# A change to a kernel

A Trainium2 kernel in raw Bass. Each change is traced through the code before it is run; then its result is given, and at the end why.

## The inputs

From the reference program:

~~~python
kernel_name = 'mk_perceiver_d1_seqx_r8_88a35f'
~~~

The reference program's inputs, by name, type and shape:

~~~text
x: float32 [16, 64, 256]
ctx_2048: float32 [16, 128, 256]
itok_BxS_0_1023: int32 [16, 64]
L0_xattn_W_kvc: float32 [256, 64]
L0_xattn_W_dq: float32 [256, 96]
L0_xattn_W_uq: float32 [96, 2048]
L0_xattn_W_qr: float32 [96, 1024]
L0_xattn_W_uk: float32 [64, 2048]
L0_xattn_W_kr: float32 [64, 64]
L0_xattn_W_uv: float32 [64, 2048]
L0_xattn_W_o: float32 [2048, 256]
L0_attn_W_qkv: float32 [768, 256]
L0_attn_b_qkv: float32 [768]
L0_attn_W_out: float32 [256, 256]
L0_attn_b_out: float32 [256]
L0_ffn_router_w: float32 [256, 64]
L0_ffn_router_bias: float32 [64]
L0_ffn_wg: float32 [64, 256, 64]
L0_ffn_wu: float32 [64, 256, 64]
L0_ffn_wd: float32 [64, 64, 256]
L0_ffn_swg: float32 [2, 256, 256]
L0_ffn_swu: float32 [2, 256, 256]
L0_ffn_swd: float32 [2, 256, 256]
~~~

## The kernel

This version passes the check below. Parts that the changes do not touch are left out, as marked.

~~~python
from contextlib import ExitStack
import concourse.bass as bass
from concourse import mybir
ALU = mybir.AluOpType
ACT = mybir.ActivationFunctionType
F32 = mybir.dt.float32
BF16 = mybir.dt.bfloat16
I32 = mybir.dt.int32
U32 = mybir.dt.uint32
AX = mybir.AxisListType
P = 128
NB, LQ, D = 16, 64, 256
LK = 128
N = NB * LQ
NT = N // P
BT = P // LQ
DC = D // P
H, HD = 16, 128
KVC, QC, R = 64, 96, 64
# ... lines 20 to 22 left out
HPAIR = H // 2
SD = D // H
ASCALE = float(SD ** -0.5)
NEG = -1e30
EPS = 1e-5
E, F, TOPK = 64, 64, 4
NSH, HS = 2, 256
CAP = P
SLOTS = N * TOPK
NBLK = (SLOTS + E * (CAP - 1)) // CAP
QB = 4
QBUF = 4
NQ = -(-NBLK // (QB * QBUF)) * QBUF
# ... lines 36 to 50 stand in the diff
    with stack:
        def sb(name, shape, dt=F32):
            return stack.enter_context(nc.sbuf_tensor(name, shape, dt))
        def sem(name):
            return stack.enter_context(nc.semaphore(name))
        x_sb = sb("x_sb", [P, NT, D])
        ctx_sb = sb("ctx_sb", [P, BT, D])
# ... lines 58 to 66 left out
        bv_sb = sb("bv_sb", [P, D])
        bout_sb = sb("bout_sb", [P, D])
        rw_sb = sb("rw_sb", [P, DC, E])
        rb_sb = sb("rb_sb", [P, E])
# ... lines 71 to 76 left out
        big = sb("big", [P, 8192 + H * HD])
        flat_g = big[:, 0:8192]
# ... lines 79 to 87 left out
        uvo_sb = sb("uvo_sb", [P, H // 4, 2, D])
        w_qkvT = sb("w_qkvT", [P, DC, 3 * D])
        w_outT = sb("w_outT", [P, 2, D])
        neg_mask = sb("neg_mask", [P, NT, LK], BF16)
        key_iota = sb("key_iota", [P, LK])
# ... lines 93 to 102 stand in the diff
        qcT = sb("qcT", [QC, P])
        KK = sb("KK", [P, BT, LK])
        kr_a = sb("kr_a", [P, BT * LK])
        kr_b = sb("kr_b", [P, BT * LK])
# ... lines 107 to 110 left out
        xp = sb("xp", [P, BT, HPAIR, LK])
# ... lines 112 to 114 left out
        an = sb("an", [P, D])
# ... lines 116 to 119 left out
        qbd = sb("qbd", [P, BT, DC, P // SD, LQ])
        a_max = sb("a_max", [P, BT, HPAIR])
        a_rec = sb("a_rec", [P, BT, HPAIR])
        ap = sb("ap", [P, HPAIR, BT, LQ])
        apT = sb("apT", [P, HPAIR, P])
        aON = sb("aON", [P, BT, HPAIR, SD])
# ... lines 126 to 139 stand in the diff
        hidT = sb("hidT", [P, 2, 512])
        GW = 512 * DC
        shared = big[:, 0:3 * GW]
# ... lines 143 to 145 left out
        slot_f = sb("slot_f", [P, TOPK, NT])
        slot_u = sb("slot_u", [P, TOPK, NT], U32)
        gate_j = sb("gate_j", [P, TOPK, NT])
        cnt_i = sb("cnt_i", [P, 2, E], I32)
        cnt_f = sb("cnt_f", [P, 3, E])
# ... lines 151 to 153 left out
        w_blk = big[:, 3 * GW:3 * GW + QBUF * QB * WROW].rearrange("p (k j n) -> p k j n", k=QBUF, j=QB)
# ... lines 155 to 158 left out
        chosen_b = sb("chosen_b", [P, NT, E], BF16)
        ZW = 2048
        zeros = big[:, 3 * GW:3 * GW + ZW]
        x_blk = [QT_flat[:, 1024:2048], xpT_flat[:, 0:1024], xpT_flat[:, 1024:2048],
                 ON[:, :, :, :].rearrange("p a b c -> p (a b c)")]
# ... lines 164 to 180 stand in the diff
        got = [sem(f"got{k}") for k in range(GB)]
        ld_x, ld_ctx, ld_w1, ld_w2, ld_small, ld_late, st_out = (sem(n) for n in (
            "ld_x", "ld_ctx", "ld_w1", "ld_w2", "ld_small", "ld_late", "st_out"))
        zeroed, consts, masks, mask_step = (sem(n) for n in ("zeroed", "consts", "masks", "mask_step"))
        su_pe, su_ev = sem("su_pe"), sem("su_ev")
        names = """x_stat x_aggr x_veps x_rstd x_norm x_nT_pe x_nT x_ctxT_pe x_ctxT x_kvT_pe x_kvT
            x_qcT_pe x_qcT x_kr_pe x_krb x_kr x_kvn_pe x_kvn x_q_pe x_q x_qr_pe x_sin0 x_sin1 x_qn0 x_qn1 x_qt_pe0 x_qt_pe1 x_qt_pe2 x_qt_pe3 x_qt0 x_qt1 x_qt2 x_qt3
            x_s0_pe x_s1_pe x_mx0 x_mx1 x_sub0 x_sub1 x_exp0 x_exp1
            x_pl0_pe x_ph0_pe x_pl1_pe x_ph1_pe x_pl0 x_ph0 x_pl1 x_ph1
            x_o0_pe x_o1_pe x_rec0 x_rec1 x_on0 x_on1 x_ot0_pe x_ot1_pe x_ot0 x_ot1 x_y_pe x_res
# ... lines 191 to 197 stand in the diff
        def done(eng, name, t):
            if isinstance(t, int) and t < 0:
                return
            eng.wait_ge(S[name], t + 1)
        ZEROS = NBLK * CAP * D // P // ZW
        def g_not_first(g):
            return not isinstance(g, int) or g >= QBUF
# ... lines 205 to 212 left out
        def form_uvo(g):
            bk = bank(5 + g % 3)
            return ([(bk[(j // 2) * KVC:(j // 2 + 1) * KVC, (j % 2) * D:(j % 2 + 1) * D],
                      st_kuvT[:, 1, 4 * g + j, :], w_o_sb[:, 4 * g + j, :]) for j in range(4)],
# ... lines 217 to 235 stand in the diff
            for g in range(QBUF):
                step(g, g, 0)
            with eng.Fori(1, NQ // QBUF - 1) as i:
                for k in range(QBUF):
                    step(QBUF * i + k, k, i)
            for g in range(NQ - QBUF, NQ):
                step(g, g % QBUF, g // QBUF)
        def shared_hidden(eng, ops, u):
# ... lines 244 to 247 left out
            ops.tensor_tensor(hid[:, k, :], silu[:, k, :], bank(2 + k), ALU.mult).then_inc(S["f_hid"], 1)
        def shared_result(eng, ops, u):
            done(eng, "f_y_pe", u)
            done(eng, "f_acc", u - 1)
            ops.tensor_tensor(x_sb[:, u, :], x_sb[:, u, :], bank(6)[:, 0:D],
                              ALU.add).then_inc(S["f_acc"], 1)
        @block.sync
        def _(sp):
            sp.dma_start(ctx_sb[:, :, :], ctxr[0]).then_inc(ld_ctx, 16)
            sp.dma_start(st_uqT, w_uqT).then_inc(ld_w1, 16)
            sp.dma_start(st_kuvT[:, 0, :, :], w_ukuvT[:, 0, :, :]).then_inc(ld_w1, 16)
            sp.dma_start(w_qr_sb[:, :], w_qr).then_inc(ld_w1, 16)
            sp.dma_start(st_kuvT[:, 1, :, :], w_ukuvT[:, 1, :, :]).then_inc(ld_late, 16)
            sp.dma_start(w_o_sb, w_o.rearrange("(h p) d -> p h d", p=HD)).then_inc(ld_late, 16)
            sp.dma_start(w_qkvT[:, :, :], w_qkv_T).then_inc(ld_late, 16)
            sp.dma_start(w_outT[:, :, :], w_out_T).then_inc(ld_late, 16)
            sp.dma_start(bqk_sb[:, :], b_qk).then_inc(ld_late, 16)
            sp.dma_start(bv_sb[:, :], b_v.rearrange("(o d) -> o d", o=1).to_broadcast([P, D])).then_inc(ld_late, 16)
            sp.dma_start(bout_sb[:, :], b_out.rearrange("(o d) -> o d", o=1).to_broadcast([P, D])).then_inc(ld_late, 16)
            sp.dma_start(x_sb[:, 1:, :], xr[:, 1:, :]).then_inc(ld_late, 16)
            sp.dma_start(rb_sb[:, :], router_b.rearrange("(o e) -> o e", o=1).to_broadcast([P, E])).then_inc(ld_r, 16)
            sp.dma_start(rw_sb[:, :, :], router_w.rearrange("(p c) e -> p c e", c=DC)).then_inc(ld_r, 16)
            with sp.Fori(1, NT) as t:
                done(sp, "x_ctxT_pe", t - 1)
                sp.dma_start(ctx_sb[:, :, :], ctxr[t]).then_inc(ld_ctx, 16)
            sp.wait_ge(su_ev, SETUP)
            gate, up, down = halves(shared)
            for dst, src in ((gate, swg), (up, swu)):
                sp.dma_start(dst.rearrange("p (s n) -> p s n", s=NSH),
                             src.rearrange("s (p c) h -> p s (c h)", c=DC)).then_inc(ld_shared, 16)
            sp.dma_start(down, swd.rearrange("s (n p) d -> p (s n) d", p=P)).then_inc(ld_shared, 16)
            sp.wait_ge(su_ev, SETUP + 1)
            xs_flat = xs.rearrange("(p r) d -> p (r d)", p=P)
            for n in range(ZEROS):
                sp.dma_start(xs_flat[:, n * ZW:(n + 1) * ZW], zeros).then_inc(zero_done, 16)
            picks = [sp.alloc_register(f"expert{j}") for j in range(QB)]
            def load_tokens(g, k):
                if g_not_first(g):
                    done(sp, "q_xT_pe", g - QBUF)
                sp.dma_start(x_blk[k].rearrange("p (j d) -> p j d", j=QB),
                             xs.rearrange("(g j p) d -> g p j d", j=QB, p=P)[g]).then_inc(ld_tok[k], 16)
# ... lines 289 to 294 stand in the diff
                    sp.dma_start(w_blk[:, k, j, :], w_exp[bass.ds(e, 1), :, :].rearrange("o p n -> p (o n)")).then_inc(ld_exp[k], 16)
                if not (isinstance(g, int) and g == NQ - 1):
                    if isinstance(g, int) and g == 0:
                        sp.wait_ge(scattered, 16 * TOPK * NT)
                        load_tokens(0, 0)
                    load_tokens(g + 1, (k + 1) % QBUF)
            sp.wait_ge(zero_done, 16 * ZEROS)
            sp.wait_ge(eid_ready, 1)
            run_quads(sp, load_quad)
            for t in range(NT):
                done(sp, "combined", TOPK * t + TOPK - 1)
                sp.dma_start(outr[:, t, :], x_sb[:, t, :]).then_inc(st_out, 16)
            sp.wait_ge(st_out, 16 * NT)
        @block.gpsimd
        def _(pool):
# ... lines 310 to 314 left out
            g.memset(half_neg[:, :], -0.5).then_inc(zeroed, 1)
# ... lines 316 to 319 left out
            g.iota(e_iota[:, :], pattern=[[1, E]], base=0, channel_multiplier=0,
# ... lines 321 to 343 left out
            def x_rstd(t):
                done(pool, "x_veps", t)
                g.tensor_tensor(rstd[:, 0, 1:2], rstd[:, 0, 0:1], half_neg[:, :], ALU.pow).then_inc(S["x_rstd"], 1)
            def x_qn(t):
                done(pool, "x_sin0", t)
                hh = H // 2
                g.tensor_tensor(QN[:, 0:hh, KVC:], QN[:, 0:hh, KVC:], rt_b[:, 0:hh, :], ALU.add).then_inc(S["x_qn0"], 1)
            def a_rstd(t):
                done(pool, "a_veps", t)
                g.tensor_tensor(rstd[:, 1, 1:2], rstd[:, 1, 0:1], half_neg[:, :], ALU.pow).then_inc(S["a_rstd"], 1)
            def a_qbd(t):
                done(pool, "a_q", t)
                done(pool, "a_s_pe", t - 1)
                for b in range(BT):
                    for c in range(DC):
                        last = g.tensor_tensor(
                            qbd[:, b, c, :, :],
                            qT[:, c, b * LQ:(b + 1) * LQ].unsqueeze(1).to_broadcast([P, P // SD, LQ]),
                            head_of[:, :].unsqueeze(2).to_broadcast([P, P // SD, LQ]), ALU.mult)
                        last.then_inc(S["a_qbd"], 1)
            def a_resb(t):
                done(pool, "x_res", t)
                done(pool, "a_stat", t)
                done(pool, "a_norm", t)
# ... lines 368 to 380 stand in the diff
                        out=xs, out_offset=bass.IndirectOffsetOnAxis(ap=slot_u[:, j, t:t + 1], axis=0),
                        in_=x3[:, t, :], in_offset=None).then_inc(scattered, 16)
            def store_quad(gq, k, _):
# ... lines 384 to 389 left out
            for n in range(TOPK * NT):
                t, j = divmod(n, TOPK)
# ... lines 392 to 396 left out
        def _(dve):
            v = nc.vector
            def turned_key_weights():
                dve.wait_ge(ld_w2, 48)
                v.tensor_scalar(w_kr_rot[:, 0:HALF], w_kr_sb[:, HALF:R], -1.0, None, ALU.mult).then_inc(masks, 1)
                v.tensor_copy(w_kr_rot[:, HALF:R], w_kr_sb[:, 0:HALF]).then_inc(masks, 1)
            def band_masks():
# ... lines 404 to 407 left out
                dist = xp[:, 0, :, :].rearrange("p h k -> p (h k)").rearrange("p (t k) -> p t k", t=NT)
                dist2 = rt_b[:, :, :].rearrange("p h r -> p (h r)").rearrange("p (t k) -> p t k", t=NT)
                v.tensor_tensor(dist, key_iota[:, :].unsqueeze(1).to_broadcast([P, NT, LK]),
                                seg_f[:, :].unsqueeze(2).to_broadcast([P, NT, LK]), ALU.subtract).then_inc(masks, 1)
                dve.wait_ge(masks, 4)
                v.tensor_scalar(dist2, dist, 0.0, NEG, ALU.is_gt, ALU.mult).then_inc(masks, 1)
                v.tensor_scalar(dist, dist, float(-LOOKBACK), NEG, ALU.is_lt, ALU.mult).then_inc(masks, 1)
                dve.wait_ge(masks, 6)
                v.tensor_tensor(neg_mask[:, :, :], dist, dist2, ALU.add).then_inc(masks, 1)
                dve.wait_ge(masks, 7)
            def keep(n, formed):
                _, dst, src = formed
                dve.wait_ge(su_pe, n + 1)
                v.tensor_copy(dst, src).then_inc(su_ev, 1)
            def s_uvo(g):
                keep(4 + g, form_uvo(g))
                if g == 3:
                    v.memset(zeros, 0.0).then_inc(su_ev, 1)
            def norm_stats(t, k, pre, before):
                if before:
                    done(dve, before, t)
                elif isinstance(t, int):
                    dve.wait_ge(*((ld_x, 16) if t == 0 else (ld_late, 16 * LATE)))
                v.memset(held[:, :], 0.0)
                v.bn_stats(stats[:, k, :], x_sb[:, t, :]).then_inc(S[pre + "_stat"], 1)
                done(dve, pre + "_stat", t)
                v.memset(held[:, :], 0.0)
                v.bn_aggr(mv[:, k, :], stats[:, k, :]).then_inc(S[pre + "_aggr"], 1)
                done(dve, pre + "_aggr", t)
                v.tensor_scalar(rstd[:, k, 0:1], mv[:, k, 1:2], EPS, None, ALU.add).then_inc(S[pre + "_veps"], 1)
            def norm_apply(t, k, pre, dst, reader):
                done(dve, pre + "_rstd", t)
                done(dve, reader, t - 1)
                v.tensor_scalar(dst[:, :], x_sb[:, t, :], mv[:, k, 0:1], rstd[:, k, 1:2],
                                ALU.subtract, ALU.mult).then_inc(S[pre + "_norm"], 1)
# ... lines 443 to 455 left out
            def x_kr(t):
# ... lines 457 to 460 left out
                v.tensor_tensor(kr_b[KVC:P, :], bank(0)[KVC:P, BT * LK:2 * BT * LK], rope_k_sb[KVC:P, 1, :], ALU.mult).then_inc(S["x_krb"], 1)
                done(dve, "x_krb", t)
                done(dve, "x_s1_pe", t - 1)
                v.tensor_tensor(KK[KVC:P, :, :], kr_a[KVC:P, :].rearrange("p (b k) -> p b k", b=BT),
                                kr_b[KVC:P, :].rearrange("p (b k) -> p b k", b=BT), ALU.add).then_inc(S["x_kr"], 1)
# ... lines 466 to 469 left out
            def x_rope(t):
# ... lines 471 to 473 left out
                for n, b in enumerate((4, 0)):
                    src = bank(b).rearrange("p (h r) -> p h r", h=hh)
# ... lines 476 to 484 left out
                v.tensor_tensor(QN[:, hh:, KVC:], QN[:, hh:, KVC:], rt_b[:, hh:, :], ALU.add).then_inc(S["x_qn1"], 1)
            def x_soft(t, b):
                s = ps[:, 2 * b:2 * b + 2, :].rearrange("p a (h k) -> p (a h) k", k=LK)
                done(dve, f"x_s{b}_pe", t)
                v.tensor_reduce(x_max[:, b, :], s, AX.X, ALU.max).then_inc(S[f"x_mx{b}"], 1)
                done(dve, f"x_mx{b}", t)
                done(dve, f"x_ph{b}_pe", t - 1)
                v.tensor_tensor(xp[:, b, :, :], s, x_max[:, b, :].unsqueeze(2).to_broadcast([P, HPAIR, LK]),
                                ALU.subtract).then_inc(S[f"x_sub{b}"], 1)
# ... lines 494 to 497 left out
            def x_on(t, b):
                banks = ((1, 4), (3, 0))[b]
                done(dve, f"x_o{b}_pe", t)
                for n, k in enumerate(banks):
                    o = bank(k)[:, 0:4 * (KVC + 1)].rearrange("p (h c) -> p h c", h=4)
                    v.reciprocal(x_rec[:, b, 4 * n:4 * n + 4], o[:, :, KVC]).then_inc(S[f"x_rec{b}"], 1)
                dve.wait_ge(S[f"x_rec{b}"], 2 * t + 2)
                done(dve, f"x_ot{b}_pe", t - 1)
                for n, k in enumerate(banks):
                    o = bank(k)[:, 0:4 * (KVC + 1)].rearrange("p (h c) -> p h c", h=4)
                    last = v.tensor_tensor(ON[:, b, 4 * n:4 * n + 4, :], o[:, :, 0:KVC],
                                           x_rec[:, b, 4 * n:4 * n + 4].unsqueeze(2).to_broadcast([P, 4, KVC]), ALU.mult)
                last.then_inc(S[f"x_on{b}"], 1)
            def x_res(t):
                done(dve, "x_y_pe", t)
                done(dve, "x_norm", t)
                v.tensor_tensor(x_sb[:, t, :], x_sb[:, t, :], bank(4)[:, 0:D], ALU.add).then_inc(S["x_res"], 1)
# ... lines 515 to 522 left out
            def a_v(t):
                done(dve, "a_v_pe", t)
                done(dve, "a_o_pe", t - 1)
                v.tensor_tensor(v_nat[:, :, 0:2 * SD], bank(7)[:, 0:D].rearrange("p (h d) -> p h d", h=HPAIR),
                                bv_sb[:, :].rearrange("p (h d) -> p h d", h=HPAIR), ALU.add).then_inc(S["a_v"], 1)
            def a_soft(t):
                s = ps[:, 5:7, :].rearrange("p b (h k) -> p b h k", k=LQ)
                done(dve, "a_s_pe", t)
                v.tensor_reduce(a_max[:, :, :], s, AX.X, ALU.max).then_inc(S["a_mx"], 1)
                done(dve, "a_mx", t)
                done(dve, "a_ph_pe", t - 1)
                for b in range(BT):
                    last = v.tensor_tensor(ap[:, :, b, :], s[:, b, :, :],
                                           a_max[:, b, :].unsqueeze(2).to_broadcast([P, HPAIR, LQ]), ALU.subtract)
                last.then_inc(S["a_sub"], 1)
            def a_on(t):
# ... lines 539 to 544 left out
                for par in range(2):
                    rows = slice(LQ * par, LQ * par + LQ)
                    last = v.tensor_tensor(
                        aON[rows, :, :, :], o[rows, :, :, SD * par:SD * par + SD],
                        a_rec[rows, :, :].unsqueeze(3).to_broadcast([LQ, BT, HPAIR, SD]), ALU.mult)
                last.then_inc(S["a_on"], 1)
            def a_res(t):
# ... lines 552 to 557 stand in the diff
                ("x", 6): x_kr, ("a", 3): a_v, ("x", 8): x_rope, ("a", 4.5): a_soft,
# ... lines 559 to 572 stand in the diff
                ins.then_inc(route, 1)
# ... lines 574 to 596 stand in the diff
            link(v.tensor_copy(cnt_i[:, 0, :], bank(5)[:, 0:E]))
            link(v.tensor_scalar(cnt_i[:, 1, :], cnt_i[:, 0, :], CAP - 1, None, ALU.add))
            link(v.tensor_scalar(cnt_i[:, 0, :], cnt_i[:, 1, :], CAP.bit_length() - 1, None, ALU.logical_shift_right))
            link(v.tensor_copy(cnt_f[:, 2, :], cnt_i[:, 0, :]))
            link(v.tensor_copy(cnt_f[:, 0, :], cnt_i[:, 0, :]))
            src, step = 0, 1
            while step < E:
                dst = 1 - src
                v.tensor_copy(cnt_f[:, dst, 0:step], cnt_f[:, src, 0:step]).then_inc(route, 1)
                steps[0] += 1
                link(v.tensor_tensor(cnt_f[:, dst, step:], cnt_f[:, src, step:], cnt_f[:, src, 0:E - step], ALU.add))
                src, step = dst, 2 * step
            ends = cnt_f[:, src, :]
            firsts = cnt_f[:, 1 - src, :]
            link(v.tensor_tensor(firsts, ends, cnt_f[:, 2, :], ALU.subtract))
            link(v.tensor_scalar(cnt_f[:, 2, :], ends, part_iota[:, 0:1], None, ALU.is_le))
            link(v.tensor_reduce(eid_col[:, :], cnt_f[:, 2, :], AX.X, ALU.add))
            link(v.tensor_scalar(eid_col[:, :], eid_col[:, :], float(E - 1), None, ALU.min))
            link(v.tensor_scalar(firsts, firsts, float(CAP), None, ALU.mult))
            assert steps[0] == EID_STEPS, steps
# ... lines 617 to 640 stand in the diff
                up = bank(2).rearrange("p (j w f) -> p j w f", j=QB, w=2)[:, :, 1, :]
                v.tensor_tensor(hid_q, sil_q.unsqueeze(2).to_broadcast([P, QB, 2, F]),
                                up.unsqueeze(2).to_broadcast([P, QB, 2, F]), ALU.mult).then_inc(S["q_hid"], 1)
                if not (isinstance(g, int) and g < 1):
# ... lines 645 to 656 left out
            for n in range(TOPK * NT):
                t, j = divmod(n, TOPK)
                dve.wait_ge(got[n % GB], 16 * (n // GB + 1))
                done(dve, "combined", n - 1)
                v.scalar_tensor_tensor(x_sb[:, t, :], y_got[:, n % GB, :], gate_j[:, j, t:t + 1], x_sb[:, t, :],
                                       ALU.mult, ALU.add).then_inc(S["combined"], 1)
        @block.scalar
        def _(act):
            s = nc.scalar
            for dst, src, s_ld in (
                    (x_sb[:, 0, :], xr[:, 0, :], ld_x),
# ... lines 668 to 671 left out
                act.dma_start(dst, src).then_inc(s_ld, 16)
            def x_ctxT(t):
                done(act, "x_ctxT_pe", t)
                done(act, "x_kvT_pe", t - 1)
                s.copy(ctxT[:, :, :, :], bank(0).rearrange("p (c b k) -> p c b k", c=DC, b=BT)).then_inc(S["x_ctxT"], 1)
            def x_kvT(t):
                done(act, "x_kvT_pe", t)
                done(act, "x_s1_pe", t - 1)
                s.copy(KK[0:KVC, :, :], bank(2)[0:KVC, 0:BT * LK].rearrange("p (b k) -> p b k", b=BT)).then_inc(S["x_kvT"], 1)
            def x_kvn(t):
# ... lines 682 to 685 left out
                s.copy(kv_nat[:, :, 0:KVC], bank(1)[:, 0:BT * KVC].rearrange("p (b c) -> p b c", b=BT)).then_inc(S["x_kvn"], 1)
            def x_q(t):
                done(act, "x_q_pe", t)
                done(act, "x_qt_pe3", t - 1)
                s.copy(QN[:, :, 0:KVC], ps[:, 2:4, :].rearrange("p a (h c) -> p (a h) c", c=KVC)).then_inc(S["x_q"], 1)
# ... lines 691 to 697 left out
            def x_exp(t, b):
                done(act, f"x_sub{b}", t)
                s.activation(xp[:, b, :, :], xp[:, b, :, :], ACT.Exp, scale=XSCALE).then_inc(S[f"x_exp{b}"], 1)
            def x_pl(t, b):
                done(act, f"x_pl{b}_pe", t)
                done(act, f"x_o{b}_pe", t - 1)
                s.copy(xpT[:, b, 0:4, :], bank((4, 0)[b]).rearrange("p (h n) -> p h n", h=4)).then_inc(S[f"x_pl{b}"], 1)
            def x_ot(t, b):
                done(act, f"x_ot{b}_pe", t)
                done(act, "x_y_pe", t - 1)
                s.copy(OT[:, :, :, b, :], bank((1, 2)[b]).rearrange("p (k r q) -> p k r q", k=H // 4, r=2)).then_inc(S[f"x_ot{b}"], 1)
            def a_qk(t):
                done(act, "a_qk_pe", t)
                if not isinstance(t, int) or t > 0:
# ... lines 712 to 720 left out
            def a_exp(t):
                done(act, "a_sub", t)
                s.activation(ap[:, :, :, :], ap[:, :, :, :], ACT.Exp, scale=ASCALE).then_inc(S["a_exp"], 1)
            def a_pl(t):
                done(act, "a_pl_pe", t)
                done(act, "a_o_pe", t - 1)
                s.copy(apT[:, 0:4, :], bank(7).rearrange("p (h n) -> p h n", h=4)).then_inc(S["a_pl"], 1)
                done(act, "a_ph_pe", t)
                s.copy(apT[:, 4:8, :], bank(5).rearrange("p (h n) -> p h n", h=4)).then_inc(S["a_ph"], 1)
            def a_ot(t):
# ... lines 731 to 747 stand in the diff
                s.copy(hidT[:, u % 2, :], bank(4)).then_inc(S["f_hT"], 1)
            for u in range(NT):
                done(act, "f_gu_pe", u)
                done(act, "f_hid", u - 2)
# ... lines 752 to 757 stand in the diff
                done(act, "q_up_pe", g - 1)
                s.copy(xT_q.rearrange("p (a n) -> p a n", a=2), ps[:, 0:2, :]).then_inc(S["q_xT"], 1)
            def quad(g, k, i):
# ... lines 761 to 764 left out
                if not (isinstance(g, int) and g == NQ - 1):
# ... lines 766 to 769 left out
        def _(pe):
            m = nc.tensor
            pe.wait_ge(consts, 11)
            def tr(dst, src):
                return m.transpose(dst, src, ident[0:src.shape[0], 0:src.shape[0]])
# ... lines 775 to 778 left out
            def s_uvo(g):
                if g == 0:
                    pe.wait_ge(ld_late, 16 * LATE)
                    pe.wait_ge(su_ev, 4)
                if g == 3:
                    pe.wait_ge(su_ev, 5)
# ... lines 785 to 825 left out
            def x_q(t):
                done(pe, "x_qcT", t)
                if isinstance(t, int) and t == 0:
# ... lines 829 to 831 left out
                    pe.wait_ge(su_ev, 4)
# ... lines 833 to 868 left out
            def x_p(t, b):
                done(pe, f"x_exp{b}", t)
                if b == 1:
                    done(pe, "x_ph0", t)
                lo, hi = ((4, 0), (0, 2))[b]
                for name, k, p0 in ((f"x_pl{b}_pe", lo, 0), (f"x_ph{b}_pe", hi, 4)):
                    for h in range(4):
                        last = tr(bank(k)[:, h * P:(h + 1) * P], xp[:, b, p0 + h, :])
                    last.then_inc(S[name], 1)
            def x_o(t, b):
                done(pe, f"x_pl{b}", t)
                done(pe, f"x_ph{b}", t)
                w = KVC + 1
                for n, k in enumerate(((1, 4), (3, 0))[b]):
                    for h in range(4):
                        last = m.matmul(bank(k)[:, h * w:(h + 1) * w], xpT[:, b, 4 * n + h, :], kv_nat[:, b, :],
                                        start=True, stop=True)
                last.then_inc(S[f"x_o{b}_pe"], 1)
            def x_ot(t, b):
                done(pe, f"x_on{b}", t)
                for k in range(H // 4):
                    last = tr(bank((1, 2)[b])[:, k * P:(k + 1) * P], ON[:, b, 2 * k:2 * k + 2, :])
                last.then_inc(S[f"x_ot{b}_pe"], 1)
            def x_y(t):
                done(pe, "x_ot0", t)
                done(pe, "x_ot1", t)
                if isinstance(t, int) and t == 0:
                    pe.wait_ge(su_ev, SETUP)
# ... lines 897 to 907 left out
            def a_qk(t):
                done(pe, "a_nT", t)
                done(pe, "a_res", t - 1)
# ... lines 911 to 915 left out
            def a_v(t):
                done(pe, "a_on", t - 1)
                for c in range(DC):
                    last = m.matmul(bank(7)[:, 0:D], anT[:, c, :], w_qkvT[:, c, 2 * D:3 * D],
                                    start=(c == 0), stop=(c == DC - 1))
                last.then_inc(S["a_v_pe"], 1)
            def a_s(t):
                pe.wait_ge(S["a_qbd"], 4 * t + 4)
                done(pe, "a_k", t)
                for b in range(BT):
                    for p in range(HPAIR):
                        c, h = divmod(2 * p, P // SD)
                        m.matmul(bank(5 + b)[:, p * LQ:(p + 1) * LQ], qbd[:, b, c, h:h + 2, :],
                                 kT[:, c, b * LQ:(b + 1) * LQ], start=(p == 0), stop=False,
                                 skip_group_check=True)
                    last = m.matmul(bank(5 + b), pick[:, b, :, :],
                                    causal[:, b, :].unsqueeze(1).to_broadcast([P, HPAIR, LQ]),
                                    start=False, stop=True, skip_group_check=True)
                last.then_inc(S["a_s_pe"], 1)
# ... lines 935 to 940 stand in the diff
                    last.then_inc(S[name], 1)
            def a_o(t):
                done(pe, "a_pl", t)
# ... lines 944 to 951 left out
            def a_ot(t):
                done(pe, "a_on", t)
                for b in range(BT):
                    last = tr(bank(5)[:, b * P:(b + 1) * P], aON[:, b, :, :])
                last.then_inc(S["a_ot_pe"], 1)
            def a_y(t):
                done(pe, "a_ot", t)
                for par in range(2):
# ... lines 960 to 988 stand in the diff
                done(pe, "f_silu", u - 2)
                done(pe, "f_hid", u - 2)
                gate, up, _ = halves(shared)
                for w, b in ((gate, k), (up, 2 + k)):
                    w = w.rearrange("p (s c n) -> p c s n", s=NSH, c=DC)
                    for c in range(DC):
                        last = m.matmul(bank(b), xT[:, c, u, :], w[:, c, :, :], start=(c == 0), stop=(c == DC - 1))
                last.then_inc(S["f_gu_pe"], 1)
            def down_products(u):
# ... lines 998 to 1001 left out
                for n in range(4):
                    last = m.matmul(bank(6)[:, 0:D], hidT[:, k, n * P:(n + 1) * P], down[:, n, :],
                                    start=(n == 0), stop=(n == 3))
                last.then_inc(S["f_y_pe"], 1)
            def turn_hidden(u):
                done(pe, "f_hid", u)
                done(pe, "f_hT", u - 1)
                for n in range(4):
# ... lines 1010 to 1016 stand in the diff
                    m.matmul(bank(7)[:, (t + 1) * E:], ones_b[:, :],
                             chosen_b[:, t, :].unsqueeze(1).to_broadcast([P, later, E]),
                             start=False, stop=(t == NT - 2), skip_group_check=True)
                for t in range(NT):
                    last = m.matmul(bank(5)[:, 0:E], ones_b[:, :], chosen_b[:, t, :],
                                    start=(t == 0), stop=(t == NT - 1))
                last.then_inc(rank_pe, 1)
            for u in range(NT):
# ... lines 1025 to 1027 left out
                if u == EID_AT:
                    pe.wait_ge(route, EID_STEPS)
                    m.matmul(bank(5)[0:1, 0:P], eid_col[:, :], ident[:, :], start=True, stop=True).then_inc(eid_pe, 1)
# ... lines 1031 to 1037 left out
            def turn_tokens(g, k, i):
                pe.wait_ge(ld_tok[k], 16 * (i + 1))
                done(pe, "q_xT", g - 1)
                for j in range(QB):
                    tokens = x_blk[k][:, j * D:(j + 1) * D].rearrange("p (n c) -> p c n", c=DC)
# ... lines 1043 to 1080 left out
            pe.wait_ge(eid_ready, 1)
# ... lines 1082 to 1094 left out
def expert_rows(wg, wu, wd):
    import numpy as np
    ins = np.concatenate([wg.reshape(E, P, DC, F), wu.reshape(E, P, DC, F)], axis=3).reshape(E, P, 2 * DC * F)
# ... lines 1098 to 1135 left out
~~~

## The check

Each version is built for the chip and then run in the instruction-level simulator with its race detector on. The run must end, and the outputs must be finite and agree with the reference within bounds. A version can fail by a data race, a semaphore race, a deadlock, NaN or inf, wrong values, a read of memory that it has not written, or a refusal by the build. The simulator fills memory that was never written with NaN and refuses most reads of bytes that still belong to an earlier tile.

## Change 1, to the kernel above

~~~diff
--- before.py
+++ after.py
@@ -36,15 +36,18 @@
 NBLK = NQ * QB
 WROW = 2 * DC * F + D // 2
 GB = 4
-CHOSEN_STEPS = 4 + 2 * NT + 1 + TOPK + 4
-EID_STEPS = CHOSEN_STEPS + 5 + 2 * (E.bit_length() - 1) + 5
+EID_STEPS = 5 + 2 * (E.bit_length() - 1) + 5
+SUB_STEPS = EID_STEPS + 1 + 2 * TOPK + 2
+GATE_STEPS = SUB_STEPS + 4 + 2 * TOPK
 RANKS_AT, EID_AT = 1, 3
 LATE = 8
 LEAD = 2
-ORDER = [("x", 1), ("y", 18), ("x", 2), ("a", 0), ("x", 3), ("x", 4), ("a", 0.5), ("x", 5), ("x", 6),
-         ("x", 7), ("a", 1), ("x", 8), ("a", 2), ("s", 0), ("a", 3), ("x", 9), ("s", 1), ("x", 10),
-         ("s", 2), ("x", 11), ("a", 4), ("x", 12), ("s", 3), ("a", 4.5), ("x", 12.5), ("x", 14),
-         ("x", 13), ("a", 4.7), ("a", 5), ("x", 16), ("x", 15), ("a", 6), ("x", 17), ("a", 7), ("a", 8)]
+ORDER = [("x", 1), ("b", 1), ("y", 18), ("b", 2), ("x", 2), ("a", 0), ("x", 3), ("x", 4), ("a", 0.5),
+         ("b", 3), ("x", 5), ("x", 6), ("x", 7), ("a", 1), ("x", 8), ("a", 2), ("s", 0), ("a", 3),
+         ("x", 9), ("s", 1), ("x", 10), ("b", 4), ("s", 2), ("x", 11), ("a", 4), ("x", 12), ("b", 5),
+         ("s", 3), ("a", 4.5), ("x", 12.5), ("x", 14), ("b", 6), ("x", 13), ("a", 4.7), ("a", 5),
+         ("x", 16), ("x", 15), ("a", 6), ("x", 17), ("b", 7)]
+PICKS = 11
 def build(nc, x, ctx, seg, w_kvc, w_dq, w_uqT, w_qr, w_ukuvT, w_kr, w_o, w_qkv_T, b_qk, b_v,
           w_out_T, b_out, router_w, router_b, w_exp, swg, swu, swd, rope_k, rope_q, out, xs, ys):
     stack = ExitStack()
@@ -93,10 +96,12 @@
         seg_f = sb("seg_f", [P, NT])
         e_iota = sb("e_iota", [P, E])
         half_neg = sb("half_neg", [P, 1])
-        stats = sb("stats", [P, 2, 6])
+        stats = sb("stats", [P, 3, 6])
         held = sb("held", [P, 1])
-        mv = sb("mv", [P, 2, 2])
-        rstd = sb("rstd", [P, 2, 2])
+        mv = sb("mv", [P, 3, 2])
+        rstd = sb("rstd", [P, 3, 2])
+        rn = sb("rn", [P, D])
+        rnT = sb("rnT", [P, DC, P])
         xn = sb("xn", [P, D])
         xnT = sb("xnT", [P, DC, P])
         ctxT = sb("ctxT", [P, DC, BT, LK])
@@ -126,14 +131,14 @@
         aOT = sb("aOT", [P, 2, BT, LQ])
         xT = sb("xT", [P, DC, NT, P])
         logit = sb("logit", [P, NT, E])
-        biased = sb("biased", [P, NT, E])
+        biased = sb("biased", [P, E])
         comb = sb("comb", [P, NT, E])
         chosen = sb("chosen", [P, NT, E])
         picked = sb("picked", [P, NT, E])
         slot_of = sb("slot_of", [P, NT, E])
-        top_v = sb("top_v", [P, NT, 8])
-        top_i = sb("top_i", [P, NT, 8], U32)
-        top_f = sb("top_f", [P, NT, 8])
+        top_v = sb("top_v", [P, 8])
+        top_i = sb("top_i", [P, 8], U32)
+        top_f = sb("top_f", [P, 8])
         row_s = sb("row_s", [P, 3, NT])
         silu = sb("silu", [P, 2, 512])
         hid = sb("hid", [P, 2, 512])
@@ -164,17 +169,16 @@
         y_blk = [QN_flat[:, 0:1024], QN_flat[:, 1024:2048], QT_flat[:, 0:1024],
                  OT[:, :, :, :, :].rearrange("p a b c d -> p (a b c d)")]
         xT_q = rt_b[:, :, :].rearrange("p h r -> p (h r)")
-        x3 = xp[:, :, :, :].rearrange("p a b c -> p (a b c)").rearrange("p (t d) -> p t d", t=NT)
-        is_all = qbd[:, :, :, :, :].rearrange("p a b c d -> p (a b c d)").rearrange(
-            "p (j t e) -> p j t e", j=TOPK, t=NT)
+        x3 = big[:, 5120:5120 + NT * D].rearrange("p (t d) -> p t d", t=NT)
+        is_all = big[:, 7168:7168 + NT * TOPK * E].rearrange("p (t j e) -> p t j e", j=TOPK, t=NT)
         y_got = uvo_sb[:, :, :, :].rearrange("p a b c -> p (a b c)")[:, 0:GB * D].rearrange("p (k d) -> p k d", k=GB)
         ps = stack.enter_context(nc.psum_tensor("ps", [P, 8, 512], F32))
         def bank(b):
             return ps[:, b, :]
         ld_r = sem("ld_r")
         ld_shared, zero_done, scattered = (sem(n) for n in ("ld_shared", "zero_done", "scattered"))
-        route, route_ex, rank_pe, eid_pe, slots_ready, eid_ready = (sem(n) for n in (
-            "route", "route_ex", "rank_pe", "eid_pe", "slots_ready", "eid_ready"))
+        route, route_ex, rank_pe, eid_pe, slots_ready, eid_ready, chosen_ready = (sem(n) for n in (
+            "route", "route_ex", "rank_pe", "eid_pe", "slots_ready", "eid_ready", "chosen_ready"))
         ld_tok = [sem(f"ld_tok{k}") for k in range(QBUF)]
         ld_exp = [sem(f"ld_exp{k}") for k in range(QBUF)]
         st_y = [sem(f"st_y{k}") for k in range(QBUF)]
@@ -191,7 +195,7 @@
             a_stat a_aggr a_veps a_rstd a_norm a_nT_pe a_nT a_qk_pe a_q a_k a_qbd a_v_pe a_v
             a_s_pe a_mx a_sub a_exp a_pl_pe a_ph_pe a_pl a_ph a_o_pe a_rec a_on a_ot_pe a_ot
             a_y_pe a_res a_resb
-            r_stat r_aggr r_veps r_rstd r_norm r_T_pe r_T r_l_pe""".split()
+            r_pick r_rstd r_keep r_T_pe r_T r_l_pe""".split()
         names += ["f_gu_pe", "f_silu", "f_hid", "f_hT_pe", "f_hT", "f_y_pe", "f_acc", "q_xT_pe", "q_xT",
                   "q_up_pe", "q_silu", "q_hid", "q_hT_pe", "q_hT", "q_down_pe", "q_y", "combined"]
         S = {n: sem(n) for n in names}
@@ -217,19 +221,21 @@
                     uvo_sb[:, g, :, :], bk.rearrange("p (r d) -> p r d", r=2))
         SETUP = 8
         block = stack.enter_context(nc.Block())
-        def interleave(steps, t_x, t_a):
+        def interleave(steps, t_x, t_a, t_b):
+            tiles = {"x": t_x, "y": t_a, "a": t_a, "b": t_b}
             for kind, what in ORDER:
-                if kind == "s" and t_a is None and kind in steps:
-                    steps[kind](what)
-                t = t_x if kind == "x" else None if kind == "s" else t_a
-                if t is not None and (kind, what) in steps:
-                    steps[(kind, what)](t)
+                if kind == "s":
+                    if t_a is None and kind in steps and t_x == 0:
+                        steps[kind](what)
+                elif tiles[kind] is not None and (kind, what) in steps:
+                    steps[(kind, what)](tiles[kind])
         def run_tiles(eng, steps):
-            interleave(steps, 0, None)
-            interleave(steps, 1, 0)
+            interleave(steps, 0, None, None)
+            interleave(steps, 1, 0, None)
             with eng.Fori(2, NT) as t:
-                interleave(steps, t, t - 1)
-            interleave(steps, None, NT - 1)
+                interleave(steps, t, t - 1, t - 2)
+            interleave(steps, None, NT - 1, NT - 2)
+            interleave(steps, None, None, NT - 1)
         def halves(buf):
             return buf[:, 0:GW], buf[:, GW:2 * GW], buf[:, 2 * GW:3 * GW].rearrange("p (n d) -> p n d", d=D)
         def run_quads(eng, step):
@@ -289,6 +295,8 @@
             def load_quad(g, k, _):
                 if g_not_first(g):
                     done(sp, "q_down_pe", g - QBUF)
+                elif g == 2:
+                    sp.wait_ge(route, GATE_STEPS)
                 sp.load(picks, eid_i[0:1, bass.ds(QB * g, QB)])
                 for j in range(QB):
                     e = sp.snap(picks[j], min_val=0, max_val=E - 1)
@@ -368,13 +376,19 @@
                 if isinstance(t, int) and t == 0:
                     pool.wait_ge(ld_late, 16 * LATE)
                 g.tensor_tensor(x_sb[:, t, :], x_sb[:, t, :], bout_sb[:, :], ALU.add).then_inc(S["a_resb"], 1)
-            run_tiles(pool, {("x", 1): x_rstd, ("x", 8): x_qn,
+            def r_rstd(t):
+                pool.wait_ge(S["r_pick"], PICKS * t + 3)
+                g.tensor_tensor(rstd[:, 2, 1:2], rstd[:, 2, 0:1], half_neg[:, :], ALU.pow).then_inc(S["r_rstd"], 1)
+            def r_keep(t):
+                pool.wait_ge(S["r_pick"], PICKS * t + 4)
+                if isinstance(t, int) and t == 0:
+                    pool.wait_ge(su_ev, SETUP)
+                g.tensor_copy(x3[:, t, :], rn[:, :]).then_inc(S["r_keep"], 1)
+            run_tiles(pool, {("b", 3): r_rstd, ("b", 5): r_keep, ("x", 1): x_rstd, ("x", 8): x_qn,
                              ("a", 0): a_rstd, ("a", 2): a_qbd, ("a", 3): a_resb})
-            for t in range(NT):
-                done(pool, "r_veps", t)
-                g.tensor_tensor(rstd[:, 0, 1:2], rstd[:, 0, 0:1], half_neg[:, :], ALU.pow).then_inc(S["r_rstd"], 1)
             pool.wait_ge(zero_done, 16 * ZEROS)
             pool.wait_ge(slots_ready, 1)
+            done(pool, "r_keep", NT - 1)
             for t in range(NT):
                 for j in range(TOPK):
                     g.indirect_dma_start(
@@ -552,6 +566,41 @@
                 done(dve, "a_y_pe", t)
                 done(dve, "a_resb", t)
                 v.tensor_tensor(x_sb[:, t, :], x_sb[:, t, :], bank(6)[:, 0:D], ALU.add).then_inc(S["a_res"], 1)
+            def r_norm(t):
+                def step(n, ins):
+                    ins.then_inc(S["r_pick"], 1)
+                    dve.wait_ge(S["r_pick"], PICKS * t + n)
+                done(dve, "a_res", t)
+                v.memset(held[:, :], 0.0)
+                step(1, v.bn_stats(stats[:, 2, :], x_sb[:, t, :]))
+                v.memset(held[:, :], 0.0)
+                step(2, v.bn_aggr(mv[:, 2, :], stats[:, 2, :]))
+                step(3, v.tensor_scalar(rstd[:, 2, 0:1], mv[:, 2, 1:2], EPS, None, ALU.add))
+                done(dve, "r_rstd", t)
+                done(dve, "r_T_pe", t - 1)
+                done(dve, "r_keep", t - 1)
+                v.tensor_scalar(rn[:, :], x_sb[:, t, :], mv[:, 2, 0:1], rstd[:, 2, 1:2],
+                                ALU.subtract, ALU.mult).then_inc(S["r_pick"], 1)
+            def r_choose(t):
+                def step(n, ins):
+                    ins.then_inc(S["r_pick"], 1)
+                    dve.wait_ge(S["r_pick"], PICKS * t + n)
+                done(dve, "r_l_pe", t)
+                if isinstance(t, int) and t == 0:
+                    dve.wait_ge(ld_r, 32)
+                    dve.wait_ge(su_ev, SETUP)
+                logits_t = bank(7)[:, D:D + E]
+                v.tensor_copy(logit[:, t, :], logits_t).then_inc(S["r_pick"], 1)
+                step(6, v.tensor_tensor(biased[:, :], logits_t, rb_sb[:, :], ALU.add))
+                v.memset(held[:, :], 0.0)
+                step(7, v.max(top_v[:, :], biased[:, :]))
+                v.memset(held[:, :], 0.0)
+                step(8, v.max_index(top_i[:, :], top_v[:, :], biased[:, :]))
+                step(9, v.tensor_copy(top_f[:, :], top_i[:, :]))
+                step(10, v.tensor_tensor(is_all[:, t, :, :], e_iota[:, :].unsqueeze(1).to_broadcast([P, TOPK, E]),
+                                         top_f[:, 0:TOPK].unsqueeze(2).to_broadcast([P, TOPK, E]), ALU.is_equal))
+                v.tensor_reduce(chosen[:, t, :], is_all[:, t, :, :].rearrange("p j e -> p e j"), AX.X,
+                                ALU.add).then_inc(S["r_pick"], 1)
             run_tiles(dve, {
                 "s": s_uvo,
                 ("x", 1): x_norm, ("x", 2): x_nT, ("a", 0): a_stats, ("x", 4): x_qcT, ("a", 0.5): a_norm, ("a", 1): a_nT,
@@ -559,14 +608,7 @@
                 ("x", 10): lambda t: x_soft(t, 0), ("x", 11): lambda t: x_soft(t, 1),
                 ("x", 12): lambda t: x_ph(t, 0), ("x", 14): lambda t: x_ph(t, 1),
                 ("x", 13): lambda t: x_on(t, 0), ("a", 6): a_on,
-                ("x", 15): lambda t: x_on(t, 1), ("a", 8): a_res, ("y", 18): x_res})
-            for t in range(NT):
-                norm_stats(t, 0, "r", "a_res")
-                done(dve, "r_rstd", t)
-                v.tensor_scalar(x3[:, t, :], x_sb[:, t, :], mv[:, 0, 0:1], rstd[:, 0, 1:2],
-                                ALU.subtract, ALU.mult).then_inc(S["r_norm"], 1)
-            dve.wait_ge(S["r_l_pe"], NT)
-            dve.wait_ge(ld_r, 32)
+                ("x", 15): lambda t: x_on(t, 1), ("b", 2): a_res, ("y", 18): x_res, ("b", 3): r_norm, ("b", 6): r_choose})
             steps = [0]
             def link(ins):
                 steps[0] += 1
@@ -574,23 +616,8 @@
                 dve.wait_ge(route, steps[0])
             def over_e(a):
                 return a.unsqueeze(2).to_broadcast([P, NT, E])
-            link(v.tensor_copy(logit[:, :, :], bank(1).rearrange("p (t e) -> p t e", t=NT)))
-            link(v.tensor_tensor(biased[:, :, :], logit[:, :, :],
-                                 rb_sb[:, :].unsqueeze(1).to_broadcast([P, NT, E]), ALU.add))
-            link(v.tensor_reduce(row_s[:, 0, :], logit[:, :, :], AX.X, ALU.max))
-            link(v.tensor_tensor(logit[:, :, :], logit[:, :, :], over_e(row_s[:, 0, :]), ALU.subtract))
-            for t in range(NT):
-                link(v.max(top_v[:, t, :], biased[:, t, :]))
-                link(v.max_index(top_i[:, t, :], top_v[:, t, :], biased[:, t, :]))
-            link(v.tensor_copy(top_f[:, :, :], top_i[:, :, :]))
-            for j in range(TOPK):
-                link(v.tensor_tensor(is_all[:, j, :, :], e_iota[:, :].unsqueeze(1).to_broadcast([P, NT, E]),
-                                     over_e(top_f[:, :, j]), ALU.is_equal))
-            link(v.tensor_tensor(chosen[:, :, :], is_all[:, 0, :, :], is_all[:, 1, :, :], ALU.add))
-            link(v.tensor_tensor(picked[:, :, :], is_all[:, 2, :, :], is_all[:, 3, :, :], ALU.add))
-            link(v.tensor_tensor(chosen[:, :, :], chosen[:, :, :], picked[:, :, :], ALU.add))
-            link(v.tensor_copy(chosen_b[:, :, :], chosen[:, :, :]))
-            assert steps[0] == CHOSEN_STEPS, steps
+            dve.wait_ge(S["r_pick"], PICKS * NT)
+            v.tensor_copy(chosen_b[:, :, :], chosen[:, :, :]).then_inc(chosen_ready, 1)
             for u in range(LEAD):
                 shared_hidden(dve, v, u)
             dve.wait_ge(rank_pe, 1)
@@ -617,24 +644,31 @@
             link(v.tensor_tensor(slot_of[:, :, :], bank(7).rearrange("p (t e) -> p t e", t=NT),
                                  firsts.unsqueeze(1).to_broadcast([P, NT, E]), ALU.add))
             for j in range(TOPK):
-                link(v.tensor_tensor(picked[:, :, :], is_all[:, j, :, :], slot_of[:, :, :], ALU.mult))
+                link(v.tensor_tensor(picked[:, :, :], is_all[:, :, j, :], slot_of[:, :, :], ALU.mult))
                 link(v.tensor_reduce(slot_f[:, j, :], picked[:, :, :], AX.X, ALU.add))
             v.tensor_copy(slot_u[:, :, :], slot_f[:, :, :]).then_inc(slots_ready, 1)
             dve.wait_ge(eid_pe, 1)
             v.tensor_copy(eid_i[:, :], bank(5)[0:1, 0:P]).then_inc(eid_ready, 1)
-            for u in range(LEAD, NT):
+            def shared_tile(u):
                 shared_hidden(dve, v, u)
                 shared_result(dve, v, u - 2)
-            shared_result(dve, v, NT - 2)
-            shared_result(dve, v, NT - 1)
+            shared_tile(LEAD)
+            link(v.tensor_reduce(row_s[:, 0, :], logit[:, :, :], AX.X, ALU.max))
+            link(v.tensor_tensor(logit[:, :, :], logit[:, :, :], over_e(row_s[:, 0, :]), ALU.subtract))
+            assert steps[0] == SUB_STEPS, steps
+            shared_tile(LEAD + 1)
             dve.wait_ge(route_ex, 1)
             link(v.tensor_tensor(comb[:, :, :], chosen[:, :, :], logit[:, :, :], ALU.mult))
             link(v.tensor_reduce(row_s[:, 1, :], comb[:, :, :], AX.X, ALU.add))
             link(v.reciprocal(row_s[:, 2, :], row_s[:, 1, :]))
             link(v.tensor_tensor(comb[:, :, :], comb[:, :, :], over_e(row_s[:, 2, :]), ALU.mult))
             for j in range(TOPK):
-                link(v.tensor_tensor(picked[:, :, :], is_all[:, j, :, :], comb[:, :, :], ALU.mult))
+                shared_tile(LEAD + 2 + j)
+                link(v.tensor_tensor(picked[:, :, :], is_all[:, :, j, :], comb[:, :, :], ALU.mult))
                 link(v.tensor_reduce(gate_j[:, j, :], picked[:, :, :], AX.X, ALU.add))
+            assert steps[0] == GATE_STEPS and LEAD + 2 + TOPK == NT, steps
+            shared_result(dve, v, NT - 2)
+            shared_result(dve, v, NT - 1)
             def quad(g, k, i):
                 done(dve, "q_silu", g)
                 done(dve, "q_hT_pe", g - 1)
@@ -731,17 +765,18 @@
                 done(act, "a_ot_pe", t)
                 done(act, "a_y_pe", t - 1)
                 s.copy(aOT[:, :, :, :], bank(5)[:, 0:2 * P].rearrange("p (b r q) -> p r b q", b=BT, r=2)).then_inc(S["a_ot"], 1)
+            def r_T(t):
+                done(act, "r_T_pe", t)
+                done(act, "r_l_pe", t - 1)
+                src = bank(7)[:, 0:D].rearrange("p (c n) -> p c n", c=DC)
+                s.copy(rnT[:, :, :], src).then_inc(S["r_T"], 1)
+                s.copy(xT[:, :, t, :], src).then_inc(S["r_T"], 1)
             run_tiles(act, {
                 ("x", 1): x_ctxT, ("x", 3): x_kvT, ("a", 2): a_qk, ("x", 5): x_kvn, ("x", 7): x_q,
                 ("x", 9): x_qt, ("a", 4.7): a_exp, ("x", 10): lambda t: x_exp(t, 0),
                 ("x", 12.5): lambda t: x_exp(t, 1), ("a", 5): a_pl,
                 ("x", 12): lambda t: x_pl(t, 0), ("x", 14): lambda t: x_pl(t, 1),
-                ("a", 7): a_ot, ("x", 16): lambda t: x_ot(t, 0), ("x", 17): lambda t: x_ot(t, 1)})
-            for t in range(NT):
-                done(act, "r_T_pe", t)
-                s.copy(xT[:, :, t, :], bank(0)[:, 0:DC * P].rearrange("p (c n) -> p c n", c=DC)).then_inc(S["r_T"], 1)
-            act.wait_ge(route, 4)
-            s.activation(logit[:, :, :], logit[:, :, :], ACT.Exp).then_inc(route_ex, 1)
+                ("b", 1): a_ot, ("b", 4): r_T, ("x", 16): lambda t: x_ot(t, 0), ("x", 17): lambda t: x_ot(t, 1)})
             def turned(u):
                 done(act, "f_hT_pe", u)
                 done(act, "f_y_pe", u - 2)
@@ -752,6 +787,9 @@
                 s.activation(silu[:, u % 2, :], bank(u % 2), ACT.Silu).then_inc(S["f_silu"], 1)
                 if u > 0:
                     turned(u - 1)
+                if u == LEAD + 1:
+                    act.wait_ge(route, SUB_STEPS)
+                    s.activation(logit[:, :, :], logit[:, :, :], ACT.Exp).then_inc(route_ex, 1)
             turned(NT - 1)
             def xT_copy(g):
                 done(act, "q_xT_pe", g)
@@ -935,6 +973,8 @@
             def a_p(t):
                 done(pe, "a_exp", t)
                 done(pe, "a_v", t)
+                if not isinstance(t, int) or t > 0:
+                    pe.wait_ge(S["r_pick"], PICKS * (t - 1) + 6)
                 for name, k, p0 in (("a_pl_pe", 7, 0), ("a_ph_pe", 5, 4)):
                     for h in range(4):
                         last = tr(bank(k)[:, h * P:(h + 1) * P], ap[:, p0 + h, :, :])
@@ -960,29 +1000,30 @@
                     last = m.matmul(bank(6)[:, 0:D], aOT[:, par, :, :], w_outT[:, par, :],
                                     start=(par == 0), stop=(par == 1))
                 last.then_inc(S["a_y_pe"], 1)
+            def r_T(t):
+                pe.wait_ge(S["r_pick"], PICKS * t + 4)
+                done(pe, "a_v", t + 1) if not (isinstance(t, int) and t == NT - 1) else None
+                if isinstance(t, int) and t == 0:
+                    pe.wait_ge(ld_r, 32)
+                odd_even = rn[:, :].rearrange("p (n c) -> p c n", c=DC)
+                for c in range(DC):
+                    last = tr(bank(7)[:, c * P:(c + 1) * P], odd_even[:, c, :])
+                last.then_inc(S["r_T_pe"], 1)
+            def r_l(t):
+                pe.wait_ge(S["r_T"], 2 * t + 2)
+                for c in range(DC):
+                    last = m.matmul(bank(7)[:, D:D + E], rnT[:, c, :], rw_sb[:, c, :],
+                                    start=(c == 0), stop=(c == DC - 1))
+                last.then_inc(S["r_l_pe"], 1)
             run_tiles(pe, {
                 "s": s_uvo,
                 ("x", 1): x_ctxT, ("x", 2): x_nT, ("a", 1): a_nT, ("x", 3): x_kvT, ("x", 4): x_qcT,
                 ("a", 2): a_qk, ("x", 5): x_kvn, ("x", 6): x_kr, ("x", 7): x_q, ("a", 3): a_v,
                 ("x", 8): x_qr, ("a", 4): a_s, ("x", 9): x_qt, ("x", 10): lambda t: x_s(t, 0),
                 ("a", 5): a_p, ("x", 11): lambda t: x_s(t, 1), ("a", 6): a_o,
-                ("x", 12): lambda t: x_p(t, 0), ("a", 7): a_ot, ("x", 13): lambda t: x_o(t, 0),
-                ("a", 8): a_y, ("x", 14): lambda t: x_p(t, 1), ("x", 15): lambda t: x_o(t, 1),
+                ("x", 12): lambda t: x_p(t, 0), ("b", 1): a_ot, ("x", 13): lambda t: x_o(t, 0),
+                ("b", 2): a_y, ("b", 4): r_T, ("b", 5): r_l, ("x", 14): lambda t: x_p(t, 1), ("x", 15): lambda t: x_o(t, 1),
                 ("x", 16): lambda t: x_ot(t, 0), ("x", 17): lambda t: x_ot(t, 1), ("y", 18): x_y})
-            pe.wait_ge(ld_r, 32)
-            for t in range(NT):
-                done(pe, "r_norm", t)
-                done(pe, "r_T", t - 1)
-                odd_even = x3[:, t, :].rearrange("p (n c) -> p c n", c=DC)
-                for c in range(DC):
-                    last = tr(bank(0)[:, c * P:(c + 1) * P], odd_even[:, c, :])
-                last.then_inc(S["r_T_pe"], 1)
-                done(pe, "r_T", t)
-                for c in range(DC):
-                    last = m.matmul(bank(1)[:, t * E:(t + 1) * E], xT[:, c, t, :], rw_sb[:, c, :],
-                                    start=(c == 0), stop=(c == DC - 1))
-                last.then_inc(S["r_l_pe"], 1)
-            pe.wait_ge(route, 1)
             pe.wait_ge(ld_shared, 48)
             def up_products(u):
                 k = u % 2
@@ -1010,7 +1051,7 @@
                     last = tr(bank(4)[:, n * P:(n + 1) * P], hid[:, u % 2, n * P:(n + 1) * P])
                 last.then_inc(S["f_hT_pe"], 1)
             def ranks():
-                pe.wait_ge(route, CHOSEN_STEPS)
+                pe.wait_ge(chosen_ready, 1)
                 m.matmul(bank(7), tri[:, :], chosen_b[:, :, :], start=True, stop=False, skip_group_check=True)
                 for t in range(NT - 1):
                     later = NT - 1 - t
~~~

### Trace

1. Hunks in order.
- Constants: EID_STEPS rebased to zero, new SUB_STEPS and GATE_STEPS, new ORDER with kind "b", PICKS = 11.
- Buffers: `stats`, `mv`, `rstd` gain row 2; `rn`, `rnT` are new; `biased` and `top_*` shrink to one tile; `x3` moves to big[5120:7168], `is_all` to big[7168:9216].
- Semaphores: `chosen_ready`, `r_pick`, `r_keep` added, several r_ names removed.
- `interleave` and `run_tiles`: a third tile index.
- SP: `load_quad` waits on `route` at g == 2.
- Pool: `r_rstd` moves inside the tile loop and `r_keep` is added there.
- DVE: `r_norm` and `r_choose` inside the loop; softmax and gates are spread among the shared tiles.
- ACT: `r_T` in the loop; Exp at u == 3.
- PE: `a_p` waits on `r_pick`; `r_T` and `r_l` use bank 7; the old router loop and its waits are removed.

2. Step counts. Five links over cnt, six doubling rounds of two (12), then five more give 22, and EID_STEPS = 5 + 12 + 5 = 22. `slot_of` and eight slot links give 31, the two softmax links 33 = SUB_STEPS. Four plus eight more give 45 = GATE_STEPS. LEAD + 2 + TOPK = 8 = NT, and shared tiles 2, 3, 4 to 7 are each done once. Results 0 to 5 come in `shared_tile`, then 6 and 7. All asserts hold.

3. Does `r_pick` count to 11 per tile? Stats 1, aggr 2, veps 3, norm 4, logit 5, biased 6, max 7, index 8, copy 9, is_equal 10, reduce 11. Only DVE increments it, and the Trainium skill's page on PSUM states that the VectorE queue is strict FIFO. The intermediate threshold values therefore have one meaning.

4. Bank 7. In the loop at i = 2 the tiles are x = 2, a = 1, b = 0. PE issues `a_v(1)`; `r_T(0)` waits `done(pe, "a_v", t + 1)`, so DVE has emptied bank 7. ACT copies twice; `r_l` waits `2 * t + 2`, both copies. DVE reads logits after `r_l_pe`. PE `a_p(1)` waits 11*0 + 6, after both logit reads. The next `a_v` waits `a_on` of the earlier tile, which follows `a_o` and hence `a_pl`. For tile 7, `a_o(7)` had already waited on `a_pl`. No collision is found.

5. Deadlock in the loop? DVE meets `r_norm` (b3) before `a_v` (a3); PE meets `a_v` before `r_T` (b4); ACT `r_T` follows x_exp 0; PE `r_l` (b5) precedes x14; DVE `r_choose` (b6) precedes PE `a_p` (a5). Pool reaches `r_rstd` after `a_rstd`, whose input DVE makes earlier. The moved `a_ot`, `a_y`, `a_res` precede `a_qk`, which waits `a_res` of t - 1. No cycle appears.

6. Shared phase. ACT at u = 3 does silu(3) and turned(2), then waits route 33. DVE reaches 33 after `shared_tile(2)`, which needs silu(2) and result 0 only. It then does `shared_tile(3)` with silu(3) present and waits `route_ex`. This ends. The removed `pe.wait_ge(route, 1)` guarded bank 1; that bank now last belongs to x_ot, and `x_y(7)` on PE waits `x_ot0` and `x_ot1`, which closes banks 0 to 3.

7. Overlap in `big`. WROW = 384, so each w_blk slot is 1536 wide: slot 0 3072 to 4608, slot 1 4608 to 6144, slot 2 6144 to 7680, slot 3 7680 to 9216. Slot 1 overlaps x3, but SP has waited `scattered` in step 0. Slots 2 and 3 overlap is_all; g == 2 waits GATE_STEPS = 45, after the last is_all read. Closed.

8. First-trip waits of the "b" tile. The calls are `interleave(steps, 0, None, None)`, `interleave(steps, 1, 0, None)`, the loop with `t - 2`, then NT - 2 = 6 and NT - 1 = 7. Tile b = 0 exists only on the first trip of `eng.Fori(2, NT)`, where `t - 2` is a loop value and not a Python int. For kind "b" the test `isinstance(t, int) and t == 0` is thus never true: the ints it receives are 6 and 7. Tile a = 0, by contrast, is a true int in the second call.

9. Which waits vanish by this? Pool `pool.wait_ge(su_ev, SETUP)` in `r_keep`; DVE `dve.wait_ge(ld_r, 32)` and `dve.wait_ge(su_ev, SETUP)` in `r_choose`; PE `pe.wait_ge(ld_r, 32)` in `r_T`. None is emitted.

10. Is su_ev still ordered another way? PE `x_y(0)` is called with int 0 and waits `su_ev` SETUP; then `a_y(0)`, `a_res(0)`, `r_norm(0)` and pick 4 lead to Pool and DVE. The setup reads of `big` are therefore ordered before x3 and is_all writes. This part closes.

11. Is ld_r ordered another way? It is incremented by the two SP DMAs into `rb_sb` and `rw_sb`. The old PE and DVE waits on it are both deleted. The other late loads count on `ld_late`, and its 16 * LATE says nothing of ld_r; the Trainium skill's DMA page says that completion is not FIFO per issuing engine and that only the full semaphore count means landed. SP itself never waits on ld_r. No other wait on it is printed; some PE and DVE lines are left out, and the verdict rests on the printed ones.

12. The consequence: at b = 0 PE `r_l` reads `rw_sb[:, c, :]`, and DVE reads `rb_sb[:, :]`, with nothing ordering either after its DMA write. The data will probably have landed in time, since two tiles of work pass first, so NaN or wrong values are less likely than a race report.

13. Space: `rn` and `rnT` add 2048 bytes and the extra rows 40; `biased` gives back 1792 and `top_*` 672. The total falls.

14. Ranking: the counts, banks and overlaps hold. The unemitted ld_r waits exist on every schedule. The forecast is an unordered pair, the DMA write of `rw_sb` against the PE read, with `rb_sb` following.

Verdict before the run: it fails with a data race (chance of passing: 6 in 100).

### Result

The version passed the check.

## Why change 1 passed

A near version failed with a data race:

~~~text
RaceCondition: Single-core race (core 0)
READ(big) without proper synchronization with prior op WRITE(big) which is Pool instruction #103, but this READ is only synchronized with Pool instructions through #102. The current op is SDMA packets on SWDGE queue 0 (qPoolDynamic) engines 0,1,2,3,4,5,6,7,8,9,10,11,12,13,14,15 (#28 on engine 0).
Prior Instruction I-678 :  PL TensorCopy wait:S[r_pick]>=81 out=[dt.float32@big_set+6912:[[10240, 128], [1, 256]]] in=[dt.float32@rn_set:[[256, 128], [1, 256]]]  update:S[r_keep]++1
[cut]
~~~

From that version to this one:

~~~diff
--- before.py
+++ after.py
@@ -389,4 +389,5 @@
             pool.wait_ge(zero_done, 16 * ZEROS)
             pool.wait_ge(slots_ready, 1)
+            done(pool, "r_keep", NT - 1)
             for t in range(NT):
                 for j in range(TOPK):
~~~

The easiest place to break is the source of the token scatter. `r_keep` copies `rn` into `x3[:, t, :]` on Pool, and the indirect DMAs then read `in_=x3[:, t, :]`. The new line `done(pool, "r_keep", NT - 1)` makes Pool wait for the last copy before issuing them.

The near version differs only by lacking that line. Its message fits: `big_set+6912` is 5120 + 7 × 256, the slice of tile 7, and `wait:S[r_pick]>=81` is 11 × 7 + 4. Synchronization reached Pool #102 but not TensorCopy #103. By the printed order, the Pool instruction just before copy 7 is the `pow` of `r_rstd(7)`. `r_norm` waits `done(dve, "r_rstd", t)`, so DVE sees that instruction for tile 7, and `slots_ready` likely carries this to Pool. Nothing in DVE waits for copy 7.

Program order on Pool does not close it. The message shows this, and the Trainium skill's GPSIMD page says that completion of an instruction does not hold back the next one, while other cores may still be writing.

Before the change, DVE wrote `x3`, and PE's reads and the later DVE chain stood between those writes and `slots_ready`. The move to Pool made the new wait necessary. The simulator pass does not settle chip behaviour.

The trace in hindsight. The forecast was wrong. Steps 8 and 9 rightly see that the `t == 0` guards in the "b" steps get no Python 0, but step 11 goes from a missing `ld_r` wait to no order, and steps 12 and 14 repeat that as "nothing ordering" and "an unordered pair". It used "not FIFO per issuing engine" without checking engine counts. The Trainium skill's DMA page also says that the semaphore increment lands after every earlier write from that SDMA engine.

`rb_sb`, `rw_sb` and the later `ctx_sb` loads all span 128 partitions, likely 16 engines each. SP issues `ctxr[t]` for t ≥ 1 after the two `ld_r` DMAs. A full `ld_ctx` count for tile 1, which the consumer of that context needs before b = 0 runs, therefore likely covers both. No message confirms this.

No step visited the scatter: step 7 took `x3` only as an overlap with the weight slots, and there missed that slot 2 (6144 to 7680) also overlaps `x3`. The same `scattered` wait, before g = 1, covers it.

To carry over. When a copy moves to Pool and a DMA issued from Pool reads its result, check for a wait on the last copy's semaphore. Before calling a DMA unordered for want of its own wait, check whether a later DMA on the same queue and all the same engines is waited for at full count.
